# A change to a kernel

A Trainium2 kernel in raw Bass. Each change is traced through the code before it is run; then its result is given, and at the end why.

## The inputs

From the reference program:

~~~python
kernel_name = 'mk_cond_seq_d2_seqx_r4_13ce27'
~~~

The reference program's inputs, by name, type and shape:

~~~text
x: float32 [16, 256, 256]
cond_1024: float32 [16, 256]
mask_BxSxSx11_ik0: int32 [16, 256, 256, 11]
L0_cond_W_self: float32 [256, 512]
L0_cond_b_self: float32 [256]
L0_cond_w_bias: float32 [11]
L0_cond_b_bias: float32 []
L0_cond_Wq: float32 [2, 256, 256]
L0_cond_bq: float32 [2, 256]
L0_cond_Wk: float32 [2, 256, 256]
L0_cond_bk: float32 [2, 256]
L0_cond_Wout: float32 [2, 16, 16, 256]
L0_cond_bout: float32 [2, 256]
L1_cond_mat_qkv_w: float32 [768, 256]
L1_cond_q_bias: float32 [256]
L1_cond_v_bias: float32 [256]
L1_cond_scale_mul: float32 [1, 16, 1, 1]
L1_cond_proj_w: float32 [256, 256]
L1_cond_proj_b: float32 [256]
L1_cond_ada_w: float32 [1536, 256]
L1_cond_ada_b: float32 [1536]
L1_cond_fc1_w: float32 [1024, 256]
L1_cond_fc1_b: float32 [1024]
L1_cond_fc2_w: float32 [256, 1024]
L1_cond_fc2_b: float32 [256]
~~~

## The kernel

This version passes the check below. Parts that the changes do not touch are left out, as marked.

~~~python
from contextlib import ExitStack
import concourse.bass as bass
from concourse import mybir
from concourse.alu_op_type import AluOpType as ALU
F32 = mybir.dt.float32
BF16 = mybir.dt.bfloat16
I32 = mybir.dt.int32
ACT = mybir.ActivationFunctionType
AX_X = mybir.AxisListType.X
P = 128
B, N, F = 16, 256, 256
T = N // P
C2 = F // P
H, HD = 16, 16
HT = P // HD
M, L = 20, 11
G4 = 4 * M
DFF = 1024
NEG = -9000000000000000.0
LN_EPS = 1e-06
NORM_EPS2 = 1e-24
MAX_SCALE_MUL = 4.605170185988092
SEED = 1597463007.0
SLOT = 16
NSLOT = 6
KROWS = NSLOT * SLOT
Q_PARTS = (0, 0, 0, 1, 1, 2)
K_PARTS = (0, 1, 2, 0, 1, 0)
def ge(eng, sem, value):
    if not isinstance(value, int) or value > 0:
        eng.wait_ge(sem, value)
def turns(turn, eng, stages):
    def peeled(i):
        turn(*(i - back if 0 <= i - back < B else None for back in range(stages)), i % 2)
    for i in range(5):
        peeled(i)
    with eng.Fori(0, (B - 6) // 2) as i:
        turn(*(i * 2 + 5 - back for back in range(stages)), 1)
        turn(*(i * 2 + 6 - back for back in range(stages)), 0)
    for i in range(B - 1, B + stages - 1):
        peeled(i)
def loads(b, par):
    return (b - par) * 8 + 16
def following(f):
    return None if f is None or (isinstance(f, int) and f == B - 1) else f + 1
def build(nc, t):
    with ExitStack() as top:
        def alloc(scope, name, shape, dt=F32):
            return scope.enter_context(nc.sbuf_tensor(name, shape, dt))
        def sems(scope, *names):
            return [scope.enter_context(nc.semaphore(n)) for n in names]
        ps = top.enter_context(nc.psum_tensor("ps", [P, 8, 512], F32))
# ... lines 53 to 72 left out
        LATE = 9 * 16
        with ExitStack() as graph:
# ... lines 75 to 85 left out
            with ExitStack() as setup:
# ... lines 87 to 109 left out
                def _(sp):
                    sp.dma_start(condT[:], t["condT"].rearrange("(k p) b -> p k b", p=P)).then_inc(first_in, 16)
                    sp.dma_start(w_c[:], t["w_selfT"][F:2 * F, :].rearrange("(k p) n -> p k n", p=P)).then_inc(first_in, 16)
                    sp.dma_start(w_x[:], t["w_selfT"][0:F, :].rearrange("(k p) n -> p k n", p=P)).then_inc(first_in, 16)
                    for k in range(C2):
                        sp.dma_start(x20[:, k, :].rearrange("p (b m) -> p b m", m=M),
                                     t["xT"][k * P:(k + 1) * P, :].rearrange("p (b n) -> p b n", b=B)[:, :, 0:M]
                                     ).then_inc(first_in, 16)
                    sp.dma_start(w_k[:], t["w_kT"].rearrange("d (k p) n -> p d k n", p=P)).then_inc(kv_in, 16)
                    sp.dma_start(w_o[:], t["w_oT"].rearrange("d (k p) n -> p d k n", p=P)).then_inc(kv_in, 16)
                    sp.dma_start(w_ada[:], t["w_adaT"].rearrange("(k p) n -> p k n", p=P)).then_inc(ada_in, 16)
                    sp.dma_start(w_q[:], t["w_qT"].rearrange("d (k p) n -> p d k n", p=P)).then_inc(kv_in, 16)
                    sp.wait_ge(kv_in, 48)
                    sp.wait_ge(small_in, 9 * 16)
                @block.gpsimd
                def _(pool):
                    nc.gpsimd.memset(ident[:], 0.0).then_inc(chain, 1)
                    nc.gpsimd.memset(head_of_row[:], 1.0).then_inc(chain, 1)
                    nc.gpsimd.memset(ones[:], 1.0).then_inc(consts_set, 1)
                    nc.gpsimd.memset(neg_half[:], -0.5).then_inc(consts_set, 1)
                    nc.gpsimd.memset(ln_eps[:], LN_EPS).then_inc(consts_set, 1)
                    nc.gpsimd.memset(zero[:], 0.0).then_inc(consts_set, 1)
                    pool.wait_ge(chain, 2)
                    nc.gpsimd.affine_select(out=ident[:], in_=ident[:], compare_op=ALU.not_equal, fill=1.0, base=0,
                                            pattern=[[-1, P]], channel_multiplier=1).then_inc(consts_set, 1)
                    nc.gpsimd.affine_select(out=head_of_row[:], in_=head_of_row[:], compare_op=ALU.is_ge, fill=0.0,
                                            base=0, pattern=[[-HD, HT]], channel_multiplier=1).then_inc(chain, 1)
                    pool.wait_ge(chain, 3)
                    nc.gpsimd.affine_select(out=head_of_row[:], in_=head_of_row[:], compare_op=ALU.is_ge, fill=0.0,
                                            base=HD - 1, pattern=[[HD, HT]], channel_multiplier=-1).then_inc(consts_set, 1)
                    pool.wait_ge(consts_set, 5)
                    nc.gpsimd.tensor_copy(ident_b[:], ident[:]).then_inc(consts_set, 1)
                @block.scalar
                def _(act):
# ... lines 144 to 161 left out
                    for c in range(2 * C2):
# ... lines 163 to 165 left out
                        act.wait_ge(kv_mm, 2 * c + 2)
                        nc.scalar.activation(v_all[:, c, :], ps[:, 5, 0:B * M], ACT.Copy).then_inc(kv_out, 1)
                @block.vector
                def _(dve):
# ... lines 170 to 197 left out
                    for j in range(6 * C2):
                        scaled = 2 * C2 <= j < 4 * C2
                        nc.vector.tensor_scalar(ada[:, j, :], ps[:, 6, j * B:(j + 1) * B], b_ada[:, j:j + 1],
                                                1.0 if scaled else 0.0, ALU.add, ALU.add).then_inc(ada_out, 1)
                @block.tensor
                def _(pe):
# ... lines 204 to 242 left out
        with ExitStack() as ffn:
            ffn_block(nc, ffn, t, alloc, sems, ps, dict(
                x_res=x_res, ident=ident, neg_half=neg_half, ln_eps=ln_eps, zero=zero, w_fc1=w_fc1, w_fc2=w_fc2, ada=ada, b_fc1=b_fc1, b_fc2=b_fc2))
def halves(ps, bank):
    return ps[:, bank, :].rearrange("p (a n) -> p a n", a=2)
def graph_block(nc, scope, t, alloc, sems, ps, g):
# ... lines 249 to 281 left out
    def feat_at(b):
        return x_res[:, bass.ds(b * T, T), :]
    @block.sync
    def _(sp):
        def turn(f, b, c, par):
            if f is not None:
                ge(sp, feat_mm, f - 1)
                sp.dma_start(xT[:, par], t["xT"][:, bass.ds(f * N, N)].rearrange("(k p) n -> p k n", p=P)).then_inc(xT_in[par], 16)
                ge(sp, lab_w, f - 1)
                ge(sp, cnt_made, f - 1)
                sp.dma_start(adj[:, par].rearrange("p (t e) -> p t e", t=T),
                             t["adj"][bass.ds(f * N, N), :].rearrange("(t p) e -> p t e", p=P)).then_inc(adj_in[par], 16)
            if b is not None:
                ge(sp, x_made, b - 1)
                sp.dma_start(x_in[:, 1 - par], t["x"][bass.ds(b * N, N), :].rearrange("(t p) f -> p t f", p=P)
                             ).then_inc(x_arrived[1 - par], 16)
        turns(turn, sp, 3)
    @block.gpsimd
    def _(pool):
        own = head_of_row[:].unsqueeze(2).broadcast_to([P, HT, M])
        def shift(b, par, d):
            pool.wait_ge(max_made, 2 * b + d + 1)
            nc.gpsimd.tensor_tensor(scores[:, par, d], scores[:, par, d], row_max[:, d].unsqueeze(3).broadcast_to([P, T, H, M]),
                                    ALU.subtract).then_inc(shifted, 1)
        def normalise(b, par, d):
            pool.wait_ge(rec_made, 2 * b + d + 1)
            nc.gpsimd.tensor_tensor(scores[:, par, d], scores[:, par, d], inverse[:, d].unsqueeze(3).broadcast_to([P, T, H, M]),
                                    ALU.mult).then_inc(norm_made, 1)
        def turn(f, b, c, par):
            if b is not None:
                ge(pool, vt_mm, 2 * b)
                for k in range(2 * C2):
                    nc.gpsimd.tensor_tensor(v_masked[:, k], v_all[:, k, bass.ds(b * M, M)].unsqueeze(1).broadcast_to([P, HT, M]),
                                            own, ALU.mult).then_inc(vm_made, 1)
                shift(b, 1 - par, 0)
            if f is not None:
                ge(pool, aff_mm, 2 * (f - 1))
                for k in range(2 * C2):
                    nc.gpsimd.tensor_tensor(k_blocks[:, par, k], k_all[:, k, bass.ds(f * M, M)].unsqueeze(1).broadcast_to([P, HT, M]),
                                            own, ALU.mult).then_inc(kb_made, 1)
            if b is not None:
                shift(b, 1 - par, 1)
                normalise(b, 1 - par, 0)
                normalise(b, 1 - par, 1)
        turns(turn, pool, 3)
    @block.scalar
    def _(act):
        def exponentials(b, par, d):
            act.wait_ge(shifted, 2 * b + d + 1)
            nc.scalar.activation(scores[:, par, d], scores[:, par, d], ACT.Exp).then_inc(exp_made, 1)
        def take_queries(f, par, d):
            act.wait_ge(q_mm, 2 * f + d + 1)
            for k in range(C2):
                nc.scalar.activation(qT[:, par, d, k, :], halves(ps, 2 + d)[:, k, :], ACT.Identity,
                                     bias=b_q[:, d, k:k + 1], scale=float(HD) ** -0.5).then_inc(q_out, 1)
        def take_weights(c, d):
            act.wait_ge(wT_mm, 2 * c + d + 1)
            ge(act, pv_mm, c)
            nc.scalar.activation(weightT[:, d], ps[0:G4, 6:8, :].rearrange("p t (c n) -> p t c n", c=4),
                                 ACT.Copy).then_inc(wT_out, 1)
        def turn(f, b, c, par):
            if f is not None:
                act.wait_ge(nz_made, f + 1)
                ge(act, feat_out, f)
                for k in range(C2):
                    nc.scalar.activation(cond[:, k, :], nz[:], ACT.Identity, bias=b_self[:, k:k + 1],
                                         scale=q_cond[:, k, bass.ds(f, 1)]).then_inc(cond_made, 1)
            if c is not None:
                take_weights(c, 0)
                take_weights(c, 1)
            if f is not None:
                take_queries(f, par, 0)
            if b is not None:
                exponentials(b, 1 - par, 0)
                act.wait_ge(vt_mm, 2 * b + 2)
                ge(act, pv_mm, b - 1)
                nc.scalar.activation(v_blocks[:, 1 - par], ps[0:G4, 0, :].rearrange("p (c v) -> p c v", v=64),
                                     ACT.Copy).then_inc(vb_made, 1)
                exponentials(b, 1 - par, 1)
            if f is not None:
                ge(act, aff_mm, 2 * (f - 1))
                take_queries(f, par, 1)
        turns(turn, act, 3)
    @block.vector
    def _(dve):
# ... lines 367 to 376 left out
        def nonzero(f):
            dve.wait_ge(sums_mm, f + 1)
            ge(dve, cond_made, C2 * f)
            nc.vector.tensor_scalar(nz[:], halves(ps, 4)[:, 0, :], 0.0, None, ALU.not_equal).then_inc(nz_made, 1)
        def features(f):
            dve.wait_ge(feat_mm, f + 1)
            dve.wait_ge(cond_made, C2 * (f + 1))
            nc.vector.tensor_tensor(feat_at(f), halves(ps, 1), cond[:], ALU.add).then_inc(feat_out, 1)
        def label_products(f, par):
            dve.wait_ge(adj_in[par], loads(f, par))
# ... lines 387 to 406 left out
        def take_output(c):
            dve.wait_ge(pv_mm, c + 1)
            ge(dve, out_mm, c)
            for k in range(C2):
                nc.vector.scalar_tensor_tensor(out=outT[:, k, :], in0=halves(ps, 1)[:, k, :], scalar=b_out_sum[:, k:k + 1],
                                               in1=feat_at(c)[:, k, :], op0=ALU.add, op1=ALU.add).then_inc(outT_made, 1)
        def residual(c, par):
            dve.wait_ge(out_mm, c + 1)
            dve.wait_ge(x_arrived[par], loads(c, par))
            dve.wait_ge(outT_made, C2 * (c + 1))
            nc.vector.scalar_tensor_tensor(
                out=x_res[:, bass.ds(c * T, T), :].rearrange("p t f -> p (t f)"), in0=ps[:, 0, :], scalar=0.0,
                in1=x_in[:, par].rearrange("p t f -> p (t f)"), op0=ALU.max, op1=ALU.add).then_inc(x_made, 1)
        def turn(f, b, c, par):
            if f is not None:
                nonzero(f)
                features(f)
            if b is not None:
                raw_scores(b, 1 - par, 0)
            if f is not None:
                label_products(f, par)
            if b is not None:
                raw_scores(b, 1 - par, 1)
            if c is not None:
                take_output(c)
            if b is not None:
                sums(b, 1 - par, 0)
            if f is not None:
                label_sums(f, par)
            if b is not None:
                sums(b, 1 - par, 1)
            if f is not None:
                edge_biases(f, par)
            if c is not None:
                residual(c, par)
        turns(turn, dve, 3)
    @block.tensor
    def _(pe):
        def raw_scores(b, par, d):
# ... lines 446 to 448 left out
            if d == 0:
                pe.wait_ge(nz_made, B if following(b) is None else b + 2)
                pe.wait_ge(vm_made, 2 * C2 * (b + 1))
                ge(pe, x_made, b - 1)
# ... lines 453 to 495 left out
        def output_channels(c, par, fronts):
            pe.wait_ge(wT_out, 2 * c + 2)
            pe.wait_ge(feat_out, fronts)
            pe.wait_ge(vb_made, c + 1)
            for m in range(C2):
                for d in range(2):
                    for j in range(2):
                        mm = nc.tensor.matmul(halves(ps, 1)[64 * j:64 * j + 64, m, :], v_blocks[:, par, 2 * (C2 * d + m) + j, :],
                                              weightT[:, d, :, 2 * m + j, :], start=(d == 0), stop=(d == 1))
            mm.then_inc(pv_mm, 1)
        def output_tokens(c, backs):
            pe.wait_ge(outT_made, C2 * (c + 1))
            pe.wait_ge(vb_made, backs)
            for tt in range(T):
                for k in range(C2):
                    mm = nc.tensor.transpose(ps[:, 0, (C2 * tt + k) * P:(C2 * tt + k + 1) * P], outT[:, k, tt * P:(tt + 1) * P],
                                             ident[:])
            mm.then_inc(out_mm, 1)
        def turn(f, b, c, par):
            if f is not None:
                row_sums(f, par)
                features(f, par)
            if c is not None:
                weights_of(c, par, 0)
            if b is not None:
                raw_scores(b, 1 - par, 0)
                values_transposed(b, 0)
            if c is not None:
                weights_of(c, par, 1)
            if f is not None:
                queries(f, 0)
            if b is not None:
                raw_scores(b, 1 - par, 1)
                values_transposed(b, 1)
            if c is not None:
                output_channels(c, par, B if f is None else f + 1)
            if f is not None:
                queries(f, 1)
            if c is not None:
                output_tokens(c, B if b is None else b + 1)
        turns(turn, pe, 3)
def norm_stats(nc, x_res, b, stats, stats_made):
    for tt in range(T):
        nc.vector.bn_stats(stats[:, tt, :], x_res[:, bass.ds(b * T + tt, 1), :].rearrange("p a f -> p (a f)")).then_inc(stats_made, 1)
def norm_moments(nc, stats, mean_var, mv_made):
    for tt in range(T):
        nc.vector.bn_aggr(mean_var[:, tt, :], stats[:, tt, :]).then_inc(mv_made, 1)
def norm_root(pool, nc, b, mean_var, g, var_eps, rstd, mv_made, eps_made, rstd_made):
    pool.wait_ge(mv_made, T * (b + 1))
    nc.gpsimd.tensor_tensor(var_eps[:], mean_var[:, :, 1], g["ln_eps"][:], ALU.add).then_inc(eps_made, 1)
    pool.wait_ge(eps_made, b + 1)
    nc.gpsimd.tensor_tensor(rstd[:], var_eps[:], g["neg_half"][:], ALU.pow).then_inc(rstd_made, 1)
def attention_block(nc, scope, t, alloc, sems, ps, g):
# ... lines 549 to 551 left out
    HH = T * 2 * H
    parts_dram = nc.dram_tensor("parts_dram", (2, HT, 3, HD, C2 * N), BF16, kind="Internal").ap()
    stats = alloc(scope, "stats", [P, T, 6])
    mean_var = alloc(scope, "mean_var", [P, T, 2])
# ... lines 556 to 567 left out
    parts = alloc(scope, "parts", [P, 2, 3, C2 * N], BF16)
    rest = alloc(scope, "rest", [P, 2, C2 * N])
    q_stack = alloc(scope, "q_stack", [KROWS + 1, 2, H, N], BF16)
    k_stack = alloc(scope, "k_stack", [KROWS + 1, 2, H, N], BF16)
# ... lines 572 to 580 left out
    b_gated = alloc(scope, "b_gated", [P, C2, B])
    (stats_made, mv_made, eps_made, rstd_made, xhat_made, xt_mm, x1_out, qk_mm, qk_out, v_mm, v_out, sq_made, ss_made,
     root_step, qkn_made, qkt_mm, high_made, rest_made, mid_made, low_made, parts_out, stack_in, s_mm, max_made, m_mm, m_out,
     m_low_in, m_high_in, st_mm, exp_made, pv_mm, os_out, otok_mm, den_made, otok_made, ot_mm, ot_out, proj_mm, proj_out,
     res_mm, res_made, consts, gated_bias) = sems(
        scope, "stats_made", "mv_made", "eps_made", "rstd_made", "xhat_made", "xt_mm", "x1_out", "qk_mm", "qk_out", "v_mm",
        "v_out", "sq_made", "ss_made", "root_step", "qkn_made", "qkt_mm", "high_made", "rest_made", "mid_made", "low_made",
        "parts_out", "stack_in", "s_mm", "max_made_a", "m_mm", "m_out", "m_low_in", "m_high_in", "st_mm", "exp_made_a",
        "pv_mm_a", "os_out", "otok_mm", "den_made", "otok_made", "ot_mm", "ot_out", "proj_mm", "proj_out", "res_mm",
        "res_made", "consts", "gated_bias")
    m_row_in = (m_low_in, m_high_in)
    block = scope.enter_context(nc.Block())
    SLOTS = 10
    ROW_GROUPS = 16
    FIRST = (0, 0, 1, 2, 4, 6, 8, 10, 12, 14, 16)
    def groups(s):
        return range(FIRST[s], FIRST[s + 1])
    def group_bank(n):
        return 3 + (n if n < 10 else n + 1) % 3
    def maxima_bank(i):
        return 3 + (10, 17)[i] % 3
    @block.sync
    def _(sp):
        def turn(f, b, c, d, par):
            if f is None:
                return
            ge(sp, stack_in, f * (9 * 16))
            for part, made in enumerate((high_made, mid_made, low_made)):
                for w in range(2):
                    sp.wait_ge(made, 2 * f + w + 1)
                    sp.dma_start(parts_dram[w, :, part], parts[:, w, part]).then_inc(parts_out, 16)
            sp.wait_ge(parts_out, 6 * 16 * (f + 1))
            ge(sp, st_mm, f * 8 - 8)
            def rows(stack, at, n):
                return stack[at * SLOT:(at + n) * SLOT, par].rearrange("p (h c) n -> p h (c n)", c=C2)
            def whole(w, part, n):
                return parts_dram[w, :, part:part + n].rearrange("h a d x -> (a d) h x")
            for slot, part in enumerate(Q_PARTS):
                sp.dma_start(rows(q_stack, slot, 1), whole(0, part, 1)).then_inc(stack_in, 16)
            for slot, n in ((0, 3), (3, 2), (5, 1)):
                sp.dma_start(rows(k_stack, slot, n), whole(1, 0, n)).then_inc(stack_in, 16)
        turns(turn, sp, 4)
    @block.gpsimd
    def _(pool):
        nc.gpsimd.memset(v_ones[:], 1.0).then_inc(consts, 1)
        pool.wait_ge(consts, 1)
        nc.gpsimd.memset(k_stack[KROWS:KROWS + 1], 1.0).then_inc(consts, 1)
        pool.wait_ge(consts, 2)
        norm_root(pool, nc, 0, mean_var, g, var_eps, rstd, mv_made, eps_made, rstd_made)
        def turn(f, b, c, d, par):
            ahead = following(f)
            if ahead is not None:
                norm_root(pool, nc, ahead, mean_var, g, var_eps, rstd, mv_made, eps_made, rstd_made)
            if f is not None:
                for w in range(2):
                    pool.wait_ge(mid_made, 2 * f + w + 1)
                    nc.gpsimd.tensor_tensor(parts[:, w, 2, :], rest[:, w, :], parts[:, w, 1, :], ALU.subtract).then_inc(low_made, 1)
        turns(turn, pool, 4)
    @block.scalar
    def _(act):
        def shift_scale(n, par):
            act.wait_ge(xt_mm, n + 1)
            ge(act, v_mm, n - 1)
            for k in range(C2):
                nc.scalar.activation(x1T[:, par, k, :], halves(ps, 1)[:, k, :], ACT.Identity,
                                     bias=ada[:, 4 * C2 + k, bass.ds(n, 1)],
                                     scale=ada[:, 2 * C2 + k, bass.ds(n, 1)]).then_inc(x1_out, 1)
        def square(f, tt):
            act.wait_ge(qk_out, T * f + tt + 1)
            ge(act, ss_made, f)
            nc.scalar.activation(squares[:, tt, :], qk[:, tt, :], ACT.Square).then_inc(sq_made, 1)
        def take_v(b, par):
            act.wait_ge(v_mm, b + 1)
            ge(act, pv_mm, 4 * (b - 1))
            if isinstance(b, int):
                ge(act, consts, 2)
            nc.scalar.activation(v_ones[:, par, :, :, 0:HD], halves(ps, 0).rearrange("p t (h d) -> p t h d", d=HD),
                                 ACT.Copy).then_inc(v_out, 1)
        def take_maxima(b, par, i):
            act.wait_ge(m_mm, 2 * b + i + 1)
            ge(act, m_row_in[i], 16 * b)
            nc.scalar.activation(neg_maxT[:, i, :], ps[0:HT, maxima_bank(i), 0:N // 2].bitcast(BF16), ACT.Copy).then_inc(m_out, 1)
            act.wait_ge(m_out, 2 * b + i + 1)
            act.dma_start(q_stack[KROWS:KROWS + 1, par, HT * i:HT * (i + 1)], neg_maxT[:, i, :]).then_inc(m_row_in[i], 16)
        def probabilities(c, s):
            act.wait_ge(st_mm, 8 * c + s + 1)
            ge(act, pv_mm, 4 * c + s // 2 - 1)
            nc.scalar.activation(probsT[:, s % 4, :], ps[:, 6:8, :].rearrange("p a n -> p (a n)"),
                                 ACT.Exp).then_inc(exp_made, 1)
        def take_sums(c, i):
            act.wait_ge(pv_mm, 4 * c + 2 * i + 2)
            ge(act, otok_mm, c)
            nc.scalar.activation(o_sumsT[:, i, :], ps[:, 2, :], ACT.Copy).then_inc(os_out, 1)
        def add_bias_v(d):
            act.wait_ge(ot_mm, d + 1)
            ge(act, proj_mm, d)
            for k in range(C2):
                nc.scalar.activation(oT[:, k, :], halves(ps, 0)[:, k, :], ACT.Identity, bias=b_v[:, k:k + 1]).then_inc(ot_out, 1)
        def gate(d):
            act.wait_ge(proj_mm, d + 1)
            ge(act, res_mm, d)
            if isinstance(d, int):
                ge(act, gated_bias, C2)
            for k in range(C2):
                nc.scalar.activation(projT[:, k, :], halves(ps, 1)[:, k, :], ACT.Identity, bias=b_gated[:, k, bass.ds(d, 1)],
                                     scale=ada[:, k, bass.ds(d, 1)]).then_inc(proj_out, 1)
        def turn(f, b, c, d, par):
            for s in range(SLOTS):
                if f is not None and s == 2:
                    square(f, 1)
                if c is not None and s < 8:
                    probabilities(c, s)
                if f is not None and s == 1:
                    square(f, 0)
                if b is not None and s == 2:
                    take_v(b, 1 - par)
                if f is not None and s == 4:
                    ge(act, parts_out, 6 * 16 * f)
                    for w in range(2):
                        act.wait_ge(qkt_mm, 2 * f + w + 1)
                        nc.scalar.activation(parts[:, w, 0, :], ps[:, w, :], ACT.Copy).then_inc(high_made, 1)
                if f is not None and s == 5:
                    for w in range(2):
                        act.wait_ge(rest_made, 2 * f + w + 1)
                        nc.scalar.activation(parts[:, w, 1, :], rest[:, w, :], ACT.Copy).then_inc(mid_made, 1)
                if b is not None and s == 7:
                    take_maxima(b, 1 - par, 0)
                if d is not None and s == 7:
                    add_bias_v(d)
                if c is not None and s == 6:
                    take_sums(c, 0)
                if d is not None and s == 8:
                    gate(d)
            if following(f) is not None:
                shift_scale(following(f), 1 - par)
            if c is not None:
                take_sums(c, 1)
            if b is not None:
                take_maxima(b, 1 - par, 1)
        shift_scale(0, 0)
        turns(turn, act, 4)
    @block.vector
    def _(dve):
        def normalise(n):
            dve.wait_ge(rstd_made, n + 1)
            ge(dve, xt_mm, n)
            for tt in range(T):
                nc.vector.tensor_scalar(x_hat[:, tt, :], x_res[:, bass.ds(n * T + tt, 1), :].rearrange("p a f -> p (a f)"),
                                        mean_var[:, tt, 0:1], rstd[:, tt:tt + 1], ALU.subtract, ALU.mult).then_inc(xhat_made, 1)
        def take_qk(f, tt):
            dve.wait_ge(qk_mm, T * f + tt + 1)
            ge(dve, sq_made, T * f)
            nc.vector.tensor_tensor(qk[:, tt, :], ps[:, tt, :], bias_qk[:], ALU.add).then_inc(qk_out, 1)
        STEPS = 14
        def link(f, n, ins):
            ins.then_inc(root_step, 1)
            dve.wait_ge(root_step, f * STEPS + n)
        def sum_squares(f):
            dve.wait_ge(sq_made, T * (f + 1))
            nc.vector.tensor_reduce(sum_sq[:], squares[:].rearrange("p t (h d) -> p (t h) d", d=HD), AX_X,
                                    ALU.add).then_inc(ss_made, 1)
        def first_guess(f):
            dve.wait_ge(ss_made, f + 1)
            link(f, 1, nc.vector.tensor_scalar(sum_sq[:], sum_sq[:], NORM_EPS2, None, ALU.max))
            nc.vector.tensor_scalar(minus_half[:], sum_sq[:], -0.5, None, ALU.mult).then_inc(root_step, 1)
            link(f, 3, nc.vector.tensor_scalar(root[0][:].bitcast(I32), sum_sq[:].bitcast(I32), 1, None, ALU.arith_shift_right))
            link(f, 4, nc.vector.tensor_scalar(root[1][:].bitcast(I32), root[0][:].bitcast(I32), -1.0, SEED, ALU.mult, ALU.add))
        def newton(f, n):
            old, new = root[(n + 1) % 2], root[n % 2]
            link(f, 3 * n + 5, nc.vector.tensor_tensor(root_sq[:], old[:], old[:], ALU.mult))
            link(f, 3 * n + 6, nc.vector.tensor_tensor(root_err[:], root_sq[:], minus_half[:], ALU.mult))
            link(f, 3 * n + 7, nc.vector.scalar_tensor_tensor(out=new[:], in0=root_err[:], scalar=1.5, in1=old[:],
                                                              op0=ALU.add, op1=ALU.mult))
        def unit_qk(f):
            norm = root[0]
            by = norm[:].rearrange("p (t w h) -> p t w h", t=T, w=2)
            link(f, STEPS, nc.vector.tensor_tensor(by[:, :, 0, :], by[:, :, 0, :], head_scale[:].unsqueeze(1).broadcast_to([P, T, H]),
                                                   ALU.mult))
            ge(dve, qkt_mm, 2 * f)
            nc.vector.tensor_tensor(qkn[:].rearrange("p t (h d) -> p (t h) d", d=HD), qk[:].rearrange("p t (h d) -> p (t h) d", d=HD),
                                    norm[:].unsqueeze(2).broadcast_to([P, HH, HD]), ALU.mult).then_inc(qkn_made, 1)
        def maxima(b, n):
            if n == 0:
                ge(dve, m_mm, 2 * b)
            dve.wait_ge(s_mm, ROW_GROUPS * b + n + 1)
            pair, tt = n // 2, n % 2
            nc.vector.tensor_reduce(neg_max[:, tt, 2 * pair:2 * pair + 2], halves(ps, group_bank(n)), AX_X, ALU.max,
                                    negate=True).then_inc(max_made, 1)
        def rests(f):
            for w in range(2):
                dve.wait_ge(high_made, 2 * f + w + 1)
                ge(dve, low_made, 2 * f)
                nc.vector.tensor_tensor(rest[:, w, :], ps[:, w, :], parts[:, w, 0, :], ALU.subtract).then_inc(rest_made, 1)
        def divide(d):
            dve.wait_ge(otok_mm, d + 1)
            places = ps[:, 0:2, :].rearrange("p t (g d) -> p t g d", d=2 * HD)
            nc.vector.reciprocal(denom[:], places[:, :, :, HD]).then_inc(den_made, 1)
            dve.wait_ge(den_made, d + 1)
            ge(dve, ot_mm, d)
            for tt in range(T):
                nc.vector.tensor_tensor(o_tok[:, tt, :].rearrange("p (c h d) -> p h c d", c=C2, d=HD),
                                        places[:, tt, :, 0:HD].rearrange("p (h c) d -> p h c d", c=C2),
                                        denom[:, tt, :].rearrange("p (h c) -> p h c", c=C2).unsqueeze(3).broadcast_to([P, HT, C2, HD]),
                                        ALU.mult).then_inc(otok_made, 1)
        def residual(d):
            dve.wait_ge(res_mm, d + 1)
            x = x_res[:, bass.ds(d * T, T), :].rearrange("p t f -> p (t f)")
            nc.vector.tensor_tensor(x, ps[:, 0, :], x, ALU.add).then_inc(res_made, 1)
        norm_stats(nc, x_res, 0, stats, stats_made)
        dve.wait_ge(stats_made, T)
        norm_moments(nc, stats, mean_var, mv_made)
        normalise(0)
        dve.wait_ge(g["late_weights"], g["LATE"])
        for k in range(C2):
            nc.vector.tensor_scalar(b_gated[:, k, :], ada[:, k, :], b_proj[:, k:k + 1], None, ALU.mult).then_inc(gated_bias, 1)
        def turn(f, b, c, d, par):
            ahead = following(f)
            for s in range(SLOTS):
                if f is not None and s < 2:
                    take_qk(f, s)
                if ahead is not None and s == 1:
                    norm_stats(nc, x_res, ahead, stats, stats_made)
                    dve.wait_ge(stats_made, T * (f + 2))
                if f is not None and s == 5:
                    rests(f)
                for n in (groups(s) if b is not None else ()):
                    maxima(b, n)
                    if f is not None and n == 2:
                        newton(f, 0)
                        newton(f, 1)
                if ahead is not None and s == 3:
                    norm_moments(nc, stats, mean_var, mv_made)
                if f is not None and s == 2:
                    sum_squares(f)
                    first_guess(f)
                if f is not None and s == 3:
                    if b is None:
                        newton(f, 0)
                        newton(f, 1)
                    newton(f, 2)
                    unit_qk(f)
                if d is not None and s == 6:
                    divide(d)
                if ahead is not None and s == 7:
                    normalise(ahead)
            if d is not None:
                residual(d)
        turns(turn, dve, 4)
    @block.tensor
    def _(pe):
        pe.wait_ge(g["late_weights"], g["LATE"])
        def norm_transposed(n, d):
            pe.wait_ge(xhat_made, T * (n + 1))
            if d is not None:
                pe.wait_ge(proj_out, C2 * (d + 1))
            else:
                ge(pe, rest_made, 2 * n)
            for tt in range(T):
                for k in range(C2):
                    mm = nc.tensor.transpose(halves(ps, 1)[:, k, tt * P:(tt + 1) * P], x_hat[:, tt, k * P:(k + 1) * P], ident[:])
            mm.then_inc(xt_mm, 1)
        def make_qk(f, par, tt):
            pe.wait_ge(x1_out, C2 * (f + 1))
            if tt == 0:
                ge(pe, res_made, f - 3)
                if isinstance(f, int):
                    ge(pe, rest_made, 2 * f)
            for k in range(C2):
                mm = nc.tensor.matmul(ps[:, tt, :], x1T[:, par, k, tt * P:(tt + 1) * P], w_qkv[:, k, 0:2 * F],
                                      start=(k == 0), stop=(k == C2 - 1))
            mm.then_inc(qk_mm, 1)
        def make_v(b, par, f):
            if f is not None:
                pe.wait_ge(qk_out, T * f + 1)
            else:
                ge(pe, res_made, b - 2)
            for tt in range(T):
                for k in range(C2):
                    mm = nc.tensor.matmul(halves(ps, 0)[:, tt, :], x1T[:, par, k, tt * P:(tt + 1) * P], w_qkv[:, k, 2 * F:3 * F],
                                          start=(k == 0), stop=(k == C2 - 1))
            mm.then_inc(v_mm, 1)
        def row_scores(b, par, n):
            if n == 0:
                pe.wait_ge(stack_in, 9 * 16 * (b + 1))
            if n == 12:
                pe.wait_ge(m_out, 2 * b + 1)
            elif n == 2:
                ge(pe, m_out, 2 * b)
            else:
                ge(pe, max_made, ROW_GROUPS * b + n - (1 if n < 2 or 10 <= n <= 11 else 2))
            pair, tt = n // 2, n % 2
            for j in range(2):
                mm = nc.tensor.matmul(halves(ps, group_bank(n))[:, j, :],
                                      q_stack[0:KROWS, par, 2 * pair + j, tt * P:(tt + 1) * P], k_stack[0:KROWS, par, 2 * pair + j, :],
                                      start=True, stop=True)
            mm.then_inc(s_mm, 1)
        def max_transposed(b, i):
            pe.wait_ge(max_made, ROW_GROUPS * b + 8 * (i + 1))
            for tt in range(T):
                mm = nc.tensor.transpose(ps[0:HT, maxima_bank(i), tt * P // 2:(tt + 1) * P // 2].bitcast(BF16),
                                         neg_max[:, tt, HT * i:HT * (i + 1)], ident_b[:])
            mm.then_inc(m_mm, 1)
        def split_qk(f):
            pe.wait_ge(qkn_made, f + 1)
            ge(pe, v_out, f)
            for w in range(2):
                for tt in range(T):
                    for k in range(C2):
                        mm = nc.tensor.transpose(halves(ps, w)[:, k, tt * P:(tt + 1) * P],
                                                 qkn[:, tt, w * F + k * P:w * F + (k + 1) * P], ident[:])
                mm.then_inc(qkt_mm, 1)
        def col_scores(c, par, s):
            if s % 4 == 0:
                pe.wait_ge(m_row_in[s // 4], 16 * (c + 1))
            ge(pe, exp_made, 8 * c + s)
            for j in range(2):
                place = 2 * s + j
                for kt in range(T):
                    mm = nc.tensor.matmul(ps[:, 6 + j, kt * N:(kt + 1) * N], k_stack[:, par, place, kt * P:(kt + 1) * P],
                                          q_stack[:, par, place, :], start=True, stop=True)
            mm.then_inc(st_mm, 1)
        def values(c, par, hg):
            if hg % 2 == 0:
                ge(pe, os_out, 2 * c + hg // 2)
            pe.wait_ge(exp_made, 8 * c + 2 * hg + 2)
            for kt in range(T):
                for j in range(4):
                    place = 4 * hg + j
                    mm = nc.tensor.matmul(halves(ps, 2)[32 * j:32 * j + 32, hg % 2, :],
                                          v_ones[:, par, kt, HT * (place % 2) + place // 2, :],
                                          probsT[:, (2 * hg + j // 2) % 4, (j % 2) * 2 * N + kt * N:(j % 2) * 2 * N + (kt + 1) * N],
                                          start=(kt == 0), stop=(kt == T - 1))
            mm.then_inc(pv_mm, 1)
        def output_tokens(d, f):
            pe.wait_ge(os_out, 2 * (d + 1))
            if f is not None:
                pe.wait_ge(rest_made, 2 * (f + 1))
            else:
                pe.wait_ge(v_out, B)
                ge(pe, res_made, d)
                ge(pe, proj_out, C2 * d)
            for tt in range(T):
                for hg in range(4):
                    o = (hg % 2) * N + tt * P
                    mm = nc.tensor.transpose(ps[:, tt, hg * P:(hg + 1) * P], o_sumsT[:, hg // 2, o:o + P], ident[:])
            mm.then_inc(otok_mm, 1)
        def output_channels(d):
            pe.wait_ge(otok_made, T * (d + 1))
            for tt in range(T):
                for k in range(C2):
                    mm = nc.tensor.transpose(halves(ps, 0)[:, k, tt * P:(tt + 1) * P], o_tok[:, tt, k * P:(k + 1) * P], ident[:])
            mm.then_inc(ot_mm, 1)
        def project(d):
            pe.wait_ge(ot_out, C2 * (d + 1))
            for m in range(C2):
                for k in range(C2):
                    mm = nc.tensor.matmul(halves(ps, 1)[:, m, :], w_proj[:, k, m * P:(m + 1) * P], oT[:, k, :],
                                          start=(k == 0), stop=(k == C2 - 1))
            mm.then_inc(proj_mm, 1)
        def residual(d):
            pe.wait_ge(proj_out, C2 * (d + 1))
            for tt in range(T):
                for k in range(C2):
                    mm = nc.tensor.transpose(ps[:, 0, (C2 * tt + k) * P:(C2 * tt + k + 1) * P], projT[:, k, tt * P:(tt + 1) * P],
                                             ident[:])
            mm.then_inc(res_mm, 1)
        def turn(f, b, c, d, par):
            for s in range(SLOTS):
                if c is not None and s < 8:
                    col_scores(c, par, s)
                for n in (groups(s) if b is not None else ()):
                    if n == 10:
                        max_transposed(b, 0)
                    row_scores(b, 1 - par, n)
                if f is not None and s < 2:
                    make_qk(f, par, s)
                if b is not None and s == 2:
                    make_v(b, 1 - par, f)
                if f is not None and s == 4:
                    split_qk(f)
                if d is not None and s == 6:
                    output_tokens(d, f)
                if d is not None and s == 7:
                    output_channels(d)
                if c is not None and s % 2 == 1 and s > 1:
                    values(c, par, s // 2 - 1)
                if d is not None and s == 8:
                    project(d)
                if d is not None and s == 9:
                    residual(d)
                if following(f) is not None and s == 9:
                    norm_transposed(following(f), d)
            if b is not None:
                max_transposed(b, 1)
        norm_transposed(0, None)
        turns(turn, pe, 4)
def ffn_block(nc, scope, t, alloc, sems, ps, g):
    x_res, ident, ada = g["x_res"], g["ident"], g["ada"]
    w_fc1, w_fc2, b_fc1, b_fc2 = g["w_fc1"], g["w_fc2"], g["b_fc1"], g["b_fc2"]
    DT = DFF // P
    stats = alloc(scope, "stats_f", [P, T, 6])
    mean_var = alloc(scope, "mean_var_f", [P, T, 2])
    var_eps = alloc(scope, "var_eps_f", [P, T])
    rstd = alloc(scope, "rstd_f", [P, T])
# ... lines 985 to 988 left out
    result = alloc(scope, "result", [P, 2, T * F])
    (stats_made, mv_made, eps_made, rstd_made, xhat_made, xt_mm, x2_out, fc1_mm, gelu_made, fc2_mm, outT_made, out_mm,
     result_made) = sems(
        scope, "stats_made_f", "mv_made_f", "eps_made_f", "rstd_made_f", "xhat_made_f", "xt_mm_f", "x2_out", "fc1_mm",
# ... lines 993 to 996 left out
    def _(sp):
        def turn(f, b, c, par):
            if c is not None:
                sp.wait_ge(result_made, c + 1)
                sp.dma_start(t["out"][bass.ds(c * N, N), :].rearrange("(t p) f -> p t f", p=P),
                             result[:, par, :].rearrange("p (t f) -> p t f", t=T)).then_inc(stored[par], 16)
        turns(turn, sp, 3)
        for par in range(2):
            sp.wait_ge(stored[par], 16 * (B // 2))
    @block.gpsimd
    def _(pool):
        norm_root(pool, nc, 0, mean_var, g, var_eps, rstd, mv_made, eps_made, rstd_made)
        def turn(f, b, c, par):
            if following(f) is not None:
                norm_root(pool, nc, following(f), mean_var, g, var_eps, rstd, mv_made, eps_made, rstd_made)
        turns(turn, pool, 3)
    @block.scalar
    def _(act):
        def shift_scale(n):
            act.wait_ge(xt_mm, n + 1)
            ge(act, fc1_mm, DT // 2 * n)
            for k in range(C2):
                nc.scalar.activation(x2T[:, k, :], halves(ps, 0)[:, k, :], ACT.Identity, bias=ada[:, 5 * C2 + k, bass.ds(n, 1)],
                                     scale=ada[:, 3 * C2 + k, bass.ds(n, 1)]).then_inc(x2_out, 1)
        def turn(f, b, c, par):
            if f is None:
                return
            ge(act, fc2_mm, f - 1)
            for m in range(DT):
                if m == DT - 2 and following(f) is not None:
                    shift_scale(following(f))
                if m % 2 == 0:
                    act.wait_ge(fc1_mm, DT // 2 * f + m // 2 + 1)
                nc.scalar.activation(hidden[:, par, m, :], halves(ps, 1 + m // 2)[:, m % 2, :], ACT.Gelu,
                                     bias=b_fc1[:, m:m + 1]).then_inc(gelu_made, 1)
        shift_scale(0)
        turns(turn, act, 3)
    @block.vector
    def _(dve):
        def normalise(n):
            dve.wait_ge(rstd_made, n + 1)
            ge(dve, xt_mm, n)
            for tt in range(T):
                nc.vector.tensor_scalar(x_hat[:, tt, :], x_res[:, bass.ds(n * T + tt, 1), :].rearrange("p a f -> p (a f)"),
                                        mean_var[:, tt, 0:1], rstd[:, tt:tt + 1], ALU.subtract, ALU.mult).then_inc(xhat_made, 1)
        def turn(f, b, c, par):
            ahead = following(f)
            if ahead is not None:
                norm_stats(nc, x_res, ahead, stats, stats_made)
                dve.wait_ge(stats_made, T * (f + 2))
            if c is not None:
                dve.wait_ge(fc2_mm, c + 1)
                ge(dve, out_mm, c)
                for k in range(C2):
                    nc.vector.tensor_scalar(outT[:, k, :], halves(ps, 5)[:, k, :], b_fc2[:, k:k + 1],
                                            ada[:, C2 + k, bass.ds(c, 1)], ALU.add, ALU.mult).then_inc(outT_made, 1)
            if ahead is not None:
                norm_moments(nc, stats, mean_var, mv_made)
            if c is not None:
                dve.wait_ge(out_mm, c + 1)
                ge(dve, stored[par], loads(c, par) - 16)
                nc.vector.tensor_tensor(result[:, par, :], ps[:, 6, :],
                                        x_res[:, bass.ds(c * T, T), :].rearrange("p t f -> p (t f)"), ALU.add).then_inc(result_made, 1)
            if ahead is not None:
                normalise(ahead)
        norm_stats(nc, x_res, 0, stats, stats_made)
        dve.wait_ge(stats_made, T)
        norm_moments(nc, stats, mean_var, mv_made)
        normalise(0)
        turns(turn, dve, 3)
    @block.tensor
    def _(pe):
        def norm_transposed(n):
            pe.wait_ge(xhat_made, T * (n + 1))
            ge(pe, x2_out, C2 * n)
            for tt in range(T):
                for k in range(C2):
                    mm = nc.tensor.transpose(halves(ps, 0)[:, k, tt * P:(tt + 1) * P], x_hat[:, tt, k * P:(k + 1) * P], ident[:])
            mm.then_inc(xt_mm, 1)
# ... lines 1076 to 1101 left out
        def turn(f, b, c, par):
            for m in range(DT):
                if f is not None:
                    hidden_of(f, m)
                if c is not None and m == 3:
                    back_to_tokens(c)
            if following(f) is not None:
                norm_transposed(following(f))
            if b is not None:
                output(b, 1 - par)
        norm_transposed(0)
        turns(turn, pe, 3)
def kernel(x, cond_1024, mask_BxSxSx11_ik0, L0_cond_W_self, L0_cond_b_self, L0_cond_w_bias, L0_cond_b_bias, L0_cond_Wq,
# ... lines 1115 to 1140 left out
    for name, a in arrays.items():
        a = np.ascontiguousarray(a)
        sent[f"in_{name}"] = a
        tensors[name] = nc.dram_tensor(f"in_{name}", a.shape, mybir.dt.from_np(a.dtype), kind="ExternalInput").ap()
    tensors["out"] = nc.dram_tensor("out_x", (B * N, F), F32, kind="ExternalOutput").ap()
# ... lines 1146 to 1149 left out
~~~

## The check

Each version is built for the chip and then run in the instruction-level simulator with its race detector on. The run must end, and the outputs must be finite and agree with the reference within bounds. A version can fail by a data race, a semaphore race, a deadlock, NaN or inf, wrong values, a read of memory that it has not written, or a refusal by the build. The simulator fills memory that was never written with NaN and refuses most reads of bytes that still belong to an earlier tile.

## Change 1, to the kernel above

~~~diff
--- before.py
+++ after.py
@@ -592,7 +592,7 @@
     block = scope.enter_context(nc.Block())
     SLOTS = 10
     ROW_GROUPS = 16
-    FIRST = (0, 0, 1, 2, 4, 6, 8, 10, 12, 14, 16)
+    FIRST = (0, 0, 0, 1, 3, 5, 7, 9, 12, 14, 16)
     def groups(s):
         return range(FIRST[s], FIRST[s + 1])
     def group_bank(n):
@@ -686,31 +686,31 @@
                                      scale=ada[:, k, bass.ds(d, 1)]).then_inc(proj_out, 1)
         def turn(f, b, c, d, par):
             for s in range(SLOTS):
-                if f is not None and s == 2:
+                if f is not None and s == 1:
                     square(f, 1)
                 if c is not None and s < 8:
                     probabilities(c, s)
-                if f is not None and s == 1:
+                if f is not None and s == 0:
                     square(f, 0)
                 if b is not None and s == 2:
                     take_v(b, 1 - par)
-                if f is not None and s == 4:
+                if d is not None and s == 4:
+                    add_bias_v(d)
+                if f is not None and s == 5:
                     ge(act, parts_out, 6 * 16 * f)
                     for w in range(2):
                         act.wait_ge(qkt_mm, 2 * f + w + 1)
-                        nc.scalar.activation(parts[:, w, 0, :], ps[:, w, :], ACT.Copy).then_inc(high_made, 1)
-                if f is not None and s == 5:
+                        nc.scalar.activation(parts[:, w, 0, :], ps[:, 1 - w, :], ACT.Copy).then_inc(high_made, 1)
+                if f is not None and s == 6:
                     for w in range(2):
                         act.wait_ge(rest_made, 2 * f + w + 1)
                         nc.scalar.activation(parts[:, w, 1, :], rest[:, w, :], ACT.Copy).then_inc(mid_made, 1)
+                if c is not None and s == 6:
+                    take_sums(c, 0)
+                if d is not None and s == 7:
+                    gate(d)
                 if b is not None and s == 7:
                     take_maxima(b, 1 - par, 0)
-                if d is not None and s == 7:
-                    add_bias_v(d)
-                if c is not None and s == 6:
-                    take_sums(c, 0)
-                if d is not None and s == 8:
-                    gate(d)
             if following(f) is not None:
                 shift_scale(following(f), 1 - par)
             if c is not None:
@@ -770,7 +770,7 @@
             for w in range(2):
                 dve.wait_ge(high_made, 2 * f + w + 1)
                 ge(dve, low_made, 2 * f)
-                nc.vector.tensor_tensor(rest[:, w, :], ps[:, w, :], parts[:, w, 0, :], ALU.subtract).then_inc(rest_made, 1)
+                nc.vector.tensor_tensor(rest[:, w, :], ps[:, 1 - w, :], parts[:, w, 0, :], ALU.subtract).then_inc(rest_made, 1)
         def divide(d):
             dve.wait_ge(otok_mm, d + 1)
             places = ps[:, 0:2, :].rearrange("p t (g d) -> p t g d", d=2 * HD)
@@ -796,35 +796,33 @@
         def turn(f, b, c, d, par):
             ahead = following(f)
             for s in range(SLOTS):
-                if f is not None and s < 2:
-                    take_qk(f, s)
+                if f is not None and s == 0:
+                    take_qk(f, 0)
+                    take_qk(f, 1)
                 if ahead is not None and s == 1:
                     norm_stats(nc, x_res, ahead, stats, stats_made)
                     dve.wait_ge(stats_made, T * (f + 2))
-                if f is not None and s == 5:
-                    rests(f)
+                if f is not None and s == 3:
+                    newton(f, 0)
+                    newton(f, 1)
                 for n in (groups(s) if b is not None else ()):
                     maxima(b, n)
-                    if f is not None and n == 2:
-                        newton(f, 0)
-                        newton(f, 1)
-                if ahead is not None and s == 3:
-                    norm_moments(nc, stats, mean_var, mv_made)
                 if f is not None and s == 2:
                     sum_squares(f)
                     first_guess(f)
+                if d is not None and s == 3:
+                    divide(d)
                 if f is not None and s == 3:
-                    if b is None:
-                        newton(f, 0)
-                        newton(f, 1)
                     newton(f, 2)
                     unit_qk(f)
-                if d is not None and s == 6:
-                    divide(d)
+                if ahead is not None and s == 4:
+                    norm_moments(nc, stats, mean_var, mv_made)
+                if f is not None and s == 5:
+                    rests(f)
                 if ahead is not None and s == 7:
                     normalise(ahead)
-            if d is not None:
-                residual(d)
+                if d is not None and s == 8:
+                    residual(d)
         turns(turn, dve, 4)
     @block.tensor
     def _(pe):
@@ -834,7 +832,7 @@
             if d is not None:
                 pe.wait_ge(proj_out, C2 * (d + 1))
             else:
-                ge(pe, rest_made, 2 * n)
+                ge(pe, rest_made, 2 * n - 1)
             for tt in range(T):
                 for k in range(C2):
                     mm = nc.tensor.transpose(halves(ps, 1)[:, k, tt * P:(tt + 1) * P], x_hat[:, tt, k * P:(k + 1) * P], ident[:])
@@ -880,13 +878,16 @@
                 mm = nc.tensor.transpose(ps[0:HT, maxima_bank(i), tt * P // 2:(tt + 1) * P // 2].bitcast(BF16),
                                          neg_max[:, tt, HT * i:HT * (i + 1)], ident_b[:])
             mm.then_inc(m_mm, 1)
-        def split_qk(f):
+        def split_qk(f, d):
             pe.wait_ge(qkn_made, f + 1)
-            ge(pe, v_out, f)
             for w in range(2):
+                if w == 1:
+                    ge(pe, v_out, f)
+                    if d is not None:
+                        pe.wait_ge(ot_out, C2 * (d + 1))
                 for tt in range(T):
                     for k in range(C2):
-                        mm = nc.tensor.transpose(halves(ps, w)[:, k, tt * P:(tt + 1) * P],
+                        mm = nc.tensor.transpose(halves(ps, 1 - w)[:, k, tt * P:(tt + 1) * P],
                                                  qkn[:, tt, w * F + k * P:w * F + (k + 1) * P], ident[:])
                 mm.then_inc(qkt_mm, 1)
         def col_scores(c, par, s):
@@ -913,10 +914,11 @@
             mm.then_inc(pv_mm, 1)
         def output_tokens(d, f):
             pe.wait_ge(os_out, 2 * (d + 1))
-            if f is not None:
-                pe.wait_ge(rest_made, 2 * (f + 1))
+            pe.wait_ge(v_out, min(d + 3, B) if isinstance(d, int) else d + 3)
+            if f is not None:
+                pe.wait_ge(qk_out, T * (f + 1))
             else:
-                pe.wait_ge(v_out, B)
+                pe.wait_ge(rest_made, 2 * B)
                 ge(pe, res_made, d)
                 ge(pe, proj_out, C2 * d)
             for tt in range(T):
@@ -930,15 +932,19 @@
                 for k in range(C2):
                     mm = nc.tensor.transpose(halves(ps, 0)[:, k, tt * P:(tt + 1) * P], o_tok[:, tt, k * P:(k + 1) * P], ident[:])
             mm.then_inc(ot_mm, 1)
-        def project(d):
+        def project(d, f):
             pe.wait_ge(ot_out, C2 * (d + 1))
+            if f is not None:
+                pe.wait_ge(rest_made, 2 * f + 1)
             for m in range(C2):
                 for k in range(C2):
                     mm = nc.tensor.matmul(halves(ps, 1)[:, m, :], w_proj[:, k, m * P:(m + 1) * P], oT[:, k, :],
                                           start=(k == 0), stop=(k == C2 - 1))
             mm.then_inc(proj_mm, 1)
-        def residual(d):
+        def residual(d, f):
             pe.wait_ge(proj_out, C2 * (d + 1))
+            if f is not None:
+                pe.wait_ge(rest_made, 2 * (f + 1))
             for tt in range(T):
                 for k in range(C2):
                     mm = nc.tensor.transpose(ps[:, 0, (C2 * tt + k) * P:(C2 * tt + k + 1) * P], projT[:, k, tt * P:(tt + 1) * P],
@@ -952,23 +958,24 @@
                     if n == 10:
                         max_transposed(b, 0)
                     row_scores(b, 1 - par, n)
-                if f is not None and s < 2:
-                    make_qk(f, par, s)
+                if f is not None and s == 0:
+                    make_qk(f, par, 0)
+                    make_qk(f, par, 1)
                 if b is not None and s == 2:
                     make_v(b, 1 - par, f)
-                if f is not None and s == 4:
-                    split_qk(f)
-                if d is not None and s == 6:
+                if d is not None and s == 3:
                     output_tokens(d, f)
-                if d is not None and s == 7:
+                if d is not None and s == 4:
                     output_channels(d)
+                if f is not None and s == 5:
+                    split_qk(f, d)
                 if c is not None and s % 2 == 1 and s > 1:
                     values(c, par, s // 2 - 1)
+                if d is not None and s == 7:
+                    project(d, f)
                 if d is not None and s == 8:
-                    project(d)
-                if d is not None and s == 9:
-                    residual(d)
-                if following(f) is not None and s == 9:
+                    residual(d, f)
+                if following(f) is not None and s == 8:
                     norm_transposed(following(f), d)
             if b is not None:
                 max_transposed(b, 1)
~~~

### Trace

1. The hunks, in order.
 - `FIRST` becomes (0,0,0,1,3,5,7,9,12,14,16): which slot issues which row group (banks 3-5).
 - ACT `turn`: squares move to s 0/1, `add_bias_v` to s 4, the high copy to s 5 reading `ps[:, 1 - w]`, mid to s 6, `take_sums(c,0)` at s 6, `gate` at s 7 before `take_maxima`.
 - DVE `rests`: reads `ps[:, 1 - w]`.
 - DVE `turn`: both `take_qk` at s 0, newton 0/1 at s 3, `divide` at s 3, moments at s 4, `rests` after the groups of s 5, `residual` at s 8.
 - PE `norm_transposed`: `rest_made` 2n-1.
 - PE `split_qk(f, d)`: target `1 - w`; `v_out` and `ot_out` waits only before w=1.
 - PE `output_tokens`: `v_out` d+3, at most B, always; `qk_out` or `rest_made` 2B.
 - PE `project` and `residual`: new `rest_made` waits.
 - PE `turn`: `make_qk` twice at s 0, tokens s 3, channels s 4, split s 5, project s 7, residual and `norm_transposed` s 8.

2. Row groups. Slots hold: s2: 0; s3: 1,2; s4: 3,4; s5: 5,6; s6: 7,8; s7: 9,10,11; s8: 12,13; s9: 14,15. All 16 appear once, ascending, on PE and DVE alike. The bank waits go by n, not s: n=10 (bank 5, after group 8) waits 9 maxima; n=11 (bank 3, after group 9) waits 10; `max_transposed(b,0)` (bank 4, after group 7) waits 8; n=12 (bank 4) waits `m_out` 2b+1. Regrouping leaves these intact.

3. Does w still meet its own data? `split_qk` w=0 transposes q columns into bank 1 and w=1 takes k into bank 0. The high copy puts `ps[:, 1 - w]` in `parts[:, w, 0]`, and `rests` subtracts it from `ps[:, 1 - w]`. All three agree; q goes to `parts[:, 0]` as before.

4. Bank 0 through a middle turn, f=6, b=5, c=4, d=3.
 - `make_qk(6,0)` writes it after `res_made` 3, which is `residual(2)` of the turn before.
 - `make_v(5)` waits `qk_out` 13: `take_qk(6,0)` has read.
 - `output_tokens(3)` waits `v_out` 6: `take_v(5)` has read.
 - `output_channels(3)` waits `otok_made` 8: both products of `divide` are done.
 - `split_qk` w=1 waits `ot_out` 8: both halves of `add_bias_v(3)` are done. Its `v_out` 6 is met too.
 - `residual(3)` waits `rest_made` 14; each rest waits for its high copy, so ACT and DVE are both out.
 - The next `make_qk(7,0)` waits `res_made` 4. Its `rest_made` wait is absent for a loop index, but `residual(3,6)` already took 14 on PE.
 Every writer of bank 0 has its last reader behind it.

5. Bank 1 in the same turn.
 - `make_qk(6,1)` follows `x1_out` 14, so `shift_scale(6)` has read.
 - `output_tokens(3)` waits `qk_out` 14, both tiles.
 - `split_qk` w=0 has no wait but `qkn_made` 7. Can `divide` still be reading? PE took `otok_made` 8 in `output_channels` at s 4, before s 5. No.
 - `project` waits `rest_made` 13, the rest of w=0, which reads bank 1.
 - `norm_transposed(7,3)` waits `proj_out` 8.
 While ACT does the high copy w=1 on bank 0, DVE does rest w=0 on bank 1: different banks. PE's `project` on bank 1 and rest w=1 on bank 0 again use different banks.

6. First turns. f=0: `split_qk(0,None)` w=1 skips `v_out` 0; bank 0 held only `make_qk(0,0)`, whose reader precedes squares, root and `qkn_made`. `norm_transposed(1,None)` waits `rest_made` 1: bank 1's rest. For n=0, -1 is dropped by `ge`; nothing in this block precedes it. f=1 waits `rest_made` 2 before bank 0. f=3, d=0: `v_out` 3 is `take_v(2)`, issued in that turn.

7. Last turns. f=None, b=15, c=14, d=13: `make_v` waits `res_made` 13, which `residual(12)` gives; `output_tokens` waits `v_out` min(16,16), `rest_made` 32, `res_made` 13, `proj_out` 26. All exist. d=14 and 15: `v_out` stays 16 by the `min`. `project` and `residual` with f=None need no rest wait, as no split has used the banks since. For a loop index d the plain d+3 is b+1, below 16 at most by construction: d reaches 11, giving 14.

8. Can the new orders lock? Slots of a middle turn.
 - s0: PE `make_qk` twice, DVE takes both, ACT square 0 after probability 0.
 - s1: ACT square 1 waits `qk_out` 2f+2 only; then probability 1.
 - s3: PE tokens need `take_v` (ACT s2, behind probability 2, which needs `pv_mm` 4c). `divide` stands behind maxima 1 and 2, whose matmuls PE issues before the tokens.
 - s4: channels need `divide`; `add_bias_v` then needs `ot_mm`, and probability 4 before it needs `pv_mm` 4c+1, from `values` at PE s3.
 - s5: split needs `ot_out`; the high copy needs `qkt_mm`. Probability 5 needs only 4c+1. DVE maxima 5, 6 precede `rests`, and PE issues them before the split.
 - s6: probability 6 needs `pv_mm` 4c+2, `values` at PE s5, after the split. `take_sums(c,0)` follows mid, which needs DVE `rests`.
 - s7: `col_scores` 7 needs probability 6; group 10's transpose needs maxima 7 at DVE s6; `values` hg=2 needs `os_out` 2c+1 from ACT s6. `project` needs `rest_made`; `gate` needs `proj_mm`.
 - s8: n=12 needs `m_out` 2b+1, behind `gate`, whose `project` lies in PE s7. DVE `residual` follows maxima 12, 13; PE issues both before its residual. `norm_transposed` needs `xhat_made` from DVE s7.
 Each edge points to earlier work; there is no cycle.

9. Root chain. The counts run 4 from `first_guess`, 5-7, 8-10, 11-13, then 14. Newton 0 and 1 are now unconditional at s 3, once per f, and the removed `b is None` copy is not needed. `divide` between newton 1 and 2 writes `denom` and `o_tok` only.

10. SBUF reuse under the moved calls. `oT`: `add_bias_v(d)` waits `proj_mm` d. `projT`: `gate` waits `res_mm` d. `o_tok`: `ot_mm` d; old reads of `denom` preceded `otok_made` d, which PE took before this `otok_mm`. `o_sumsT`: `take_sums(c,0)` waits `otok_mm` c, the tokens of d=c-1. `squares`: `ss_made` f. `qk` for tile 1 at s 0: `sq_made` 2f; the reader `unit_qk(f-1)` lies before the PE matmuls that produced `qk_mm`, through `qkn_made`. `parts` high: `parts_out` 96f. `rest`: `low_made` 2f.

11. Statistics. `norm_moments` at s 4 still follows the `stats_made` wait of s 1, and the earlier `normalise(f)` reads of `mean_var` are known complete through `xhat_made`, `xt_mm`, `x1_out` and the `qk_mm` that `take_qk(f)` waits for at s 0. GPSIMD waits `mv_made` from s 4 before it waits `mid_made`, which comes later, so the low parts are not blocked. `residual(d)` at s 8 updates `x_res` of d; `norm_stats` reads item f+1. These are disjoint.

12. Legality. No new operand kind: DVE still has one PSUM input in `rests`, and PE writes whole fp32 transposes in one bank. The Trainium skill asks that different engines be kept apart per PSUM bank and quadrant; steps 4 to 7 do that. The new waits are on counters each raised by one engine in its queue order (`rest_made`, `v_out`, `qk_out`, `ot_out`), so no two sources can meet a threshold.

13. Weighing. No fault was found. The riskiest new access is `split_qk` w=0 writing bank 1 without its own wait on `divide`; PE's `otok_made` wait in `output_channels` closes it. Next is `project` overwriting bank 1, closed by `pe.wait_ge(rest_made, 2 * f + 1)`. The forecast is that the version passes.

Verdict before the run: it passes the check (chance of passing: 91 in 100).

### Result

The version passed the check.

## Why change 1 passed

A near version deadlocked:

~~~text
DeadlockException: Deadlock detected!
simulate(): machine quiescent with 6 timeline(s) still parked — deadlock:
  The program has branches, so an instruction said to be still to come may never run.
  Core 0: PE is stuck at I-5667 (EventSemaphore, just before kernel.py:927): v_out (Sem167) is 16 and must be >= 17. Everything found on this core that adds to it has run; ACT I-3057 (Activation, kernel.py:657) is the last in program order.
[cut]
~~~

From that version to this one:

~~~diff
--- before.py
+++ after.py
@@ -915,5 +915,5 @@
         def output_tokens(d, f):
             pe.wait_ge(os_out, 2 * (d + 1))
-            pe.wait_ge(v_out, B if following(d + 2) is None else d + 3)
+            pe.wait_ge(v_out, min(d + 3, B) if isinstance(d, int) else d + 3)
             if f is not None:
                 pe.wait_ge(qk_out, T * (f + 1))
~~~

The easiest place to break is `output_tokens(d, f)`, now at slot 3. It overwrites banks 0 and 1, so bank 0 needs `take_v(b)` of the same turn finished. As b = d + 2, that is `v_out` d + 3. But `take_v` runs only 16 times, so the wait must stop at 16 while the pipeline drains.

`min(d + 3, B) if isinstance(d, int) else d + 3` gives 16 for d = 13, 14 and 15. In the `Fori` turns d runs from 2 to 11, so d + 3 is 5 to 14 and needs no cap.

The near version wrote `B if following(d + 2) is None else d + 3`. `following` returns None only for 15, so only d = 13 was capped. For d = 14, `following(16)` is 17, and the wait became 17. The message shows that: `v_out` "is 16 and must be >= 17", with every increment already run. The rule, from the code and the message, is that no threshold may exceed the total of its increments.

The moved `split_qk`, `project` and `residual` are covered in a middle turn by `otok_made` in `output_channels` before `split_qk`, by `ot_out` before bank 0 in `split_qk`, and by `rest_made` 2f + 1 in `project` and 2(f + 1) in `residual`.

On a chip. No chip run of this version is shown, and a pass in the simulator leaves that open.

The trace in hindsight. The forecast was right. Step 7 decided it: `v_out` is 16 at d = 13 and "stays 16 by the `min`" for 14 and 15, while loop turns reach 14. Steps 4 and 5 close the bank reuse.

Step 8 has two false words. "ACT square 1 waits `qk_out` 2f+2 only": `square` also runs `ge(act, ss_made, f)`, met by `sum_squares(f - 1)` of the turn before. "Probability 5 needs only 4c+1": it also waits `st_mm` 8c + 6, met by `col_scores` 5, which PE issues in slot 5 before the split. Neither alters the absence of a cycle. Step 10 also gives the wrong count for `denom`: its old reads end at `otok_made` 2d, not d, and 2d is what `output_channels(d - 1)` waited for, so the reuse is still safe.

The result settles, for the simulator, that the new slot orders do not lock. No deciding step rested on left-out lines.

To carry over. When a software-pipelined turn gains a wait on a counter from another stage, evaluate its threshold for every peeled drain turn against the total number of increments; a test that matches only one boundary index leaves the later drain turns uncapped.
